# Moving the first unit's row-maximum rounds from the start of the attention block into the last group of the projection block

A Trainium2 kernel in raw Bass, reviewed for correctness before it was run.

## The reference

~~~python
import numpy as np
import jax
import jax.numpy as jnp
def _softmax(x, axis=-1):
    return jax.nn.softmax(x, axis=axis)
def _gelu(x):
    return jax.nn.gelu(x, approximate=True)
def _silu(x):
    return jax.nn.silu(x)
def _sigmoid(x):
    return jax.nn.sigmoid(x)
def _layernorm(x, axis=-1, eps=1e-05):
    m = jnp.mean(x, axis=axis, keepdims=True)
    v = jnp.var(x, axis=axis, keepdims=True)
    return (x - m) / jnp.sqrt(v + eps)
def _scatter_add(tgt, idx, src, axis=0):
    return tgt.at[idx].add(src)
def _segment_sum(src, seg, n):
    return jax.ops.segment_sum(src, seg, n)
kernel_name = 'mk_recurrent_d1_jaxref_r4_4f911b'
def setup_inputs(seed: int=0):
    np.random.seed(seed)
    _w = jnp.asarray
    def _L0_attn_setup():
        import jax, jax.numpy as jnp
        import numpy as np
        D_MODEL = 512
        N_HEADS = 16
        D_HEAD = D_MODEL // N_HEADS
        B, S = (2, 512)
        EPS = 1e-05
        def _mhsa(X, ln_g, ln_b, Wq, bq, Wk, bk, Wv, bv, Wo, bo):
            n_ctx = X.shape[-2]
            mu = jnp.mean(X, axis=-1, keepdims=True)
            var = jnp.mean(jnp.square(X - mu), axis=-1, keepdims=True)
            Xn = (X - mu) * jax.lax.rsqrt(var + EPS) * ln_g + ln_b
            def split_heads(t):
                return t.reshape(t.shape[:-1] + (N_HEADS, D_HEAD)).swapaxes(-2, -3)
            Q = split_heads(Xn @ Wq + bq)
            K = split_heads(Xn @ Wk + bk)
            V = split_heads(Xn @ Wv + bv)
            scores = jnp.einsum('bhqd,bhkd->bhqk', Q, K) / jnp.sqrt(jnp.float32(D_HEAD))
            causal = jnp.tril(jnp.ones((n_ctx, n_ctx), dtype=bool))
            scores = jnp.where(causal, scores, jnp.float32(-jnp.inf))
            A = jax.nn.softmax(scores, axis=-1)
            AV = jnp.einsum('bhqk,bhkd->bhqd', A, V)
            AV = AV.swapaxes(-2, -3).reshape(X.shape[:-1] + (D_MODEL,))
            return AV @ Wo + bo
        key = jax.random.key(seed)
        ks = jax.random.split(key, 10)
        sd = 1.0 / np.sqrt(D_MODEL)
        inp = {'X': jax.random.normal(ks[0], (B, S, D_MODEL), dtype=jnp.float32), 'ln_g': jnp.ones((D_MODEL,), jnp.float32), 'ln_b': jnp.zeros((D_MODEL,), jnp.float32), 'Wq': jax.random.uniform(ks[1], (D_MODEL, D_MODEL), jnp.float32, -sd, sd), 'bq': jax.random.uniform(ks[2], (D_MODEL,), jnp.float32, -sd, sd), 'Wk': jax.random.uniform(ks[3], (D_MODEL, D_MODEL), jnp.float32, -sd, sd), 'bk': jax.random.uniform(ks[4], (D_MODEL,), jnp.float32, -sd, sd), 'Wv': jax.random.uniform(ks[5], (D_MODEL, D_MODEL), jnp.float32, -sd, sd), 'bv': jax.random.uniform(ks[6], (D_MODEL,), jnp.float32, -sd, sd), 'Wo': jax.random.uniform(ks[7], (D_MODEL, D_MODEL), jnp.float32, -sd, sd), 'bo': jax.random.uniform(ks[8], (D_MODEL,), jnp.float32, -sd, sd)}
        return inp
    _L0_attn_in = _L0_attn_setup()
    def _L0_ffn_setup():
        import jax, jax.numpy as jnp
        import numpy as np
        B, S, D, H = (8, 1024, 512, 1280)
        def ternarize_weight(w):
            abs_mean = jnp.maximum(jnp.mean(jnp.abs(w)), 1e-05)
            thr = 0.7 * abs_mean
            one = jnp.ones((), dtype=w.dtype)
            q = jnp.where(w > thr, one, jnp.where(w < -thr, -one, jnp.zeros((), dtype=w.dtype)))
            return w + jax.lax.stop_gradient(q * abs_mean - w)
        key = jax.random.key(seed)
        k1, k2, k3 = jax.random.split(key, 3)
        x = jax.random.normal(k1, (B, S, D), dtype=jnp.float32)
        w_fc = jax.random.normal(k2, (H, D), dtype=jnp.float32) / np.sqrt(D).astype(np.float32)
        w_proj = jax.random.normal(k3, (D, H), dtype=jnp.float32) / np.sqrt(H).astype(np.float32)
        return {'x': x, 'w_fc': w_fc, 'w_proj': w_proj}
    _L0_ffn_in = _L0_ffn_setup()
    _d = {'L0_attn_X': _L0_attn_in['X'], 'L0_attn_ln_g': _L0_attn_in['ln_g'], 'L0_attn_ln_b': _L0_attn_in['ln_b'], 'L0_attn_Wq': _L0_attn_in['Wq'], 'L0_attn_bq': _L0_attn_in['bq'], 'L0_attn_Wk': _L0_attn_in['Wk'], 'L0_attn_bk': _L0_attn_in['bk'], 'L0_attn_Wv': _L0_attn_in['Wv'], 'L0_attn_bv': _L0_attn_in['bv'], 'L0_attn_Wo': _L0_attn_in['Wo'], 'L0_attn_bo': _L0_attn_in['bo'], 'L0_ffn_w_fc': _L0_ffn_in['w_fc'], 'L0_ffn_w_proj': _L0_ffn_in['w_proj']}
    _x0 = _d['L0_attn_X']
    _d['L0_attn_X'] = jax.random.normal(jax.random.fold_in(jax.random.key(seed), 1), (2, 2048, 512), dtype=_x0.dtype)
    del _x0
    return _d
def reference(L0_attn_X, L0_attn_ln_g, L0_attn_ln_b, L0_attn_Wq, L0_attn_bq, L0_attn_Wk, L0_attn_bk, L0_attn_Wv, L0_attn_bv, L0_attn_Wo, L0_attn_bo, L0_ffn_w_fc, L0_ffn_w_proj):
    def _L0_attn_ref(X, ln_g, ln_b, Wq, bq, Wk, bk, Wv, bv, Wo, bo):
        import jax, jax.numpy as jnp
        import numpy as np
        D_MODEL = 512
        N_HEADS = 16
        D_HEAD = D_MODEL // N_HEADS
        B, S = (2, 512)
        EPS = 1e-05
        def _mhsa(X, ln_g, ln_b, Wq, bq, Wk, bk, Wv, bv, Wo, bo):
            n_ctx = X.shape[-2]
            mu = jnp.mean(X, axis=-1, keepdims=True)
            var = jnp.mean(jnp.square(X - mu), axis=-1, keepdims=True)
            Xn = (X - mu) * jax.lax.rsqrt(var + EPS) * ln_g + ln_b
            def split_heads(t):
                return t.reshape(t.shape[:-1] + (N_HEADS, D_HEAD)).swapaxes(-2, -3)
            Q = split_heads(Xn @ Wq + bq)
            K = split_heads(Xn @ Wk + bk)
            V = split_heads(Xn @ Wv + bv)
            scores = jnp.einsum('bhqd,bhkd->bhqk', Q, K) / jnp.sqrt(jnp.float32(D_HEAD))
            causal = jnp.tril(jnp.ones((n_ctx, n_ctx), dtype=bool))
            scores = jnp.where(causal, scores, jnp.float32(-jnp.inf))
            A = jax.nn.softmax(scores, axis=-1)
            AV = jnp.einsum('bhqk,bhkd->bhqd', A, V)
            AV = AV.swapaxes(-2, -3).reshape(X.shape[:-1] + (D_MODEL,))
            return AV @ Wo + bo
        return _mhsa(X, ln_g, ln_b, Wq, bq, Wk, bk, Wv, bv, Wo, bo)
    def _L0_ffn_ref(x, w_fc, w_proj):
        import jax, jax.numpy as jnp
        import numpy as np
        B, S, D, H = (8, 1024, 512, 1280)
        def ternarize_weight(w):
            abs_mean = jnp.maximum(jnp.mean(jnp.abs(w)), 1e-05)
            thr = 0.7 * abs_mean
            one = jnp.ones((), dtype=w.dtype)
            q = jnp.where(w > thr, one, jnp.where(w < -thr, -one, jnp.zeros((), dtype=w.dtype)))
            return w + jax.lax.stop_gradient(q * abs_mean - w)
        h = jnp.einsum('bsd,hd->bsh', x, ternarize_weight(w_fc))
        h = jnp.square(jax.nn.relu(h))
        return jnp.einsum('bsh,dh->bsd', h, ternarize_weight(w_proj))
    x = L0_attn_X
    xn = _layernorm(x, axis=-1)
    s = _L0_attn_ref(xn, L0_attn_ln_g, L0_attn_ln_b, L0_attn_Wq, L0_attn_bq, L0_attn_Wk, L0_attn_bk, L0_attn_Wv, L0_attn_bv, L0_attn_Wo, L0_attn_bo)
    g = _silu(_L0_ffn_ref(xn, L0_ffn_w_fc, L0_ffn_w_proj))
    x = x + s * g
    return x
_drawn_inputs = setup_inputs
def setup_inputs(seed=0):
    import zlib
    import numpy as np
    out = dict(_drawn_inputs(seed))
    spreads = {'L0_attn_ln_g': (1.0, 0.6), 'L0_attn_ln_b': (0.0, 0.1)}
    factors = {'L0_attn_Wq': 5.392,
     'L0_attn_bq': 8.0,
     'L0_attn_Wk': 5.366,
     'L0_attn_bk': 8.0,
     'L0_attn_bv': 3.82}
    for name, (base, spread) in spreads.items():
        noise = np.random.default_rng([zlib.crc32(name.encode()), seed]).standard_normal(out[name].shape)
        drawn = base * np.exp(spread * noise) if base else spread * noise
        out[name] = jnp.asarray(drawn.astype(out[name].dtype))
    for name, factor in factors.items():
        out[name] = (out[name] * factor).astype(out[name].dtype)
    return out
~~~

## The kernel before

This version passed the check below.

Parts that the change does not touch are left out, as marked.

~~~python
from contextlib import ExitStack
import numpy as np
import concourse.bass as bass
from concourse import mybir
from concourse.alu_op_type import AluOpType as ALU
ACT = mybir.ActivationFunctionType
F32 = mybir.dt.float32
F16 = mybir.dt.float16
BF16 = mybir.dt.bfloat16
I32 = mybir.dt.int32
AX = mybir.AxisListType
P = 128
B, S, D = 2, 2048, 512
H, DH = 16, 32
HID = 1280
KT = D // P
HT = HID // P
NT = B * S // P
G = 512
JT = G // P
CH = S // G
UNITS = B * H
EPS = 1e-5
BIG = 1e30
VW = 2 * DH + 1
V_SHIFT = 2.0 ** -9
RMAX = bass.bass_isa.ReduceOp.max
Q, K, V, O = range(4)
class Steps:
    def __init__(self, eng, sem, base=0):
        self.eng, self.sem, self.base, self.n = eng, sem, base, 0
    def did(self, instruction):
        instruction.then_inc(self.sem, 1)
        self.n += 1
    def settle(self):
        self.eng.wait_ge(self.sem, self.base + self.n)
def bare(eng, sem):
    eng.sem_inc(sem)
def weights_block(nc, x, ins, kept):
    (ln_g, ln_b, wq, bq, wk, bk, wv, bv, wo, bo, w_fc, w_proj) = ins
    with ExitStack() as ctx:
        def sb(name, shape, dt):
            return ctx.enter_context(nc.sbuf_tensor(name, shape, dt))
        def sem(name):
            return ctx.enter_context(nc.semaphore(name))
# ... lines 46 to 68 left out
        tp = ctx.enter_context(nc.psum_tensor("w_tp", [P, 4, 512], F32))
        pb = ctx.enter_context(nc.psum_tensor("w_bias", [P, 512], F32))
        ps = ctx.enter_context(nc.psum_tensor("w_sum", [P, 512], F32))
        po = ctx.enter_context(nc.psum_tensor("w_obias", [P, 512], F32))
# ... lines 73 to 92 left out
        with nc.Block() as block:
# ... lines 94 to 155 left out
            def _(dve):
# ... lines 157 to 175 left out
                for m in range(3):
# ... lines 177 to 179 left out
                    own.settle()
                    nc.vector.tensor_reduce(amax[:, m:m + 1], wg[:, m], AX.XY, ALU.max, apply_absolute_value=True).then_inc(s_amax, 1)
                    if m:
                        scales(m - 1)
# ... lines 184 to 187 left out
                dve.wait_ge(ld_w[O], 16)
                nc.vector.tensor_reduce(amax[:, O:O + 1], wf[O][:], AX.XY, ALU.max, apply_absolute_value=True).then_inc(s_amax, 1)
                tail(2)
                scales(O)
# ... lines 192 to 219 left out
            def _(pe):
# ... lines 221 to 229 left out
                pe.wait_ge(s_pool, 8)
                nc.tensor.matmul(ps[:, 0:2], ones[:], asum[:], start=True, stop=True).then_inc(s_sum, 1)
                pe.wait_ge(s_ones, 6)
                pe.wait_ge(s_vbw, 1)
                pe.wait_ge(ld_w[O], 16)
                for k in range(KT):
                    last = nc.tensor.matmul(po[:], vb_wide[:, k], wf[O][:, k], start=(k == 0), stop=(k == KT - 1))
                last.then_inc(s_obias, 1)
                for n in range(20):
                    if n % 10 == 0:
                        pe.wait_ge(s_tern, n // 10 * 2 + 2)
                    if n >= 4:
                        pe.wait_ge(s_tc, n - 3)
                    for k in range(4):
                        for src, ident in ((fc_gt if n < 10 else pr_gt, kept["ident16"]), (fc_lt if n < 10 else pr_lt, minus16)):
                            tile_ = src[:, n, k * P:(k + 1) * P] if n < 10 else src[:, k, (n - 10) * P:(n - 9) * P]
                            last = nc.tensor.matmul(tp[:, n % 4, k * P:(k + 1) * P], tile_, ident[:],
                                                    start=(src in (fc_gt, pr_gt)), stop=(src in (fc_lt, pr_lt)))
                    last.then_inc(s_tp, 1)
T_PER, PJ_PER, QK_PER = 2 * JT, 3 * KT, 2 * KT
AFTER = 3
RING = 4
GROUPS = B * CH
def project_block(nc, x, qk_dram, xf_dram, kept):
    with ExitStack() as ctx:
        def sb(name, shape, dt):
            return ctx.enter_context(nc.sbuf_tensor(name, shape, dt))
        def sem(name):
            return ctx.enter_context(nc.semaphore(name))
# ... lines 259 to 276 left out
        tps = ctx.enter_context(nc.psum_tensor("tps", [P, RING, 512], F32))
        pjs = ctx.enter_context(nc.psum_tensor("pjs", [P, RING, 512], F32))
# ... lines 279 to 284 left out
        s_own = sem("s_own")
        s_t = sem("s_t")
        s_th, s_tt = sem("s_th"), sem("s_tt")
        s_pj = sem("s_pj")
        s_pa = sem("s_pa")
        s_ph = sem("s_ph")
        s_pt = sem("s_pt")
        st_qk = [sem(f"st_qk{r}") for r in range(RING)]
        st_xf = [sem(f"st_xf{u}") for u in range(2)]
        OWN_PER = 2 * JT + 2
        def groups(eng, body):
            with eng.Fori(0, CH - 1) as it:
                for u in range(2):
                    body(it * 2 + u, it, u, True)
            for u in range(2):
                body(GROUPS - 2 + u, CH - 1, u, u == 0)
        def nxt(it, u):
            return (it, 1) if u == 0 else (it + 1, 0)
        with nc.Block() as block:
            @block.sync
            def _(sp):
                for r in range(RING):
                    sp.sem_inc(st_qk[r], 32)
                for u in range(2):
                    sp.sem_inc(st_xf[u], 64)
                def load_x(it, u):
                    sp.dma_start(xin[:, u], x[u, bass.ds(it * G, G), :].rearrange("(j p) d -> p j d", p=P)).then_inc(ld_x[u], 16)
                def store_xf(it, u):
                    for h in range(2):
                        for part, src in enumerate((f_head, f_tail)):
                            sp.dma_start(xf_dram[bass.ds(it * 2 + (8 * u + h), 1), :, part],
                                         src[:, u, :, 256 * h:256 * (h + 1)]).then_inc(st_xf[u], 16)
                for u in range(2):
                    sp.sem_inc(ld_x[u], 16)
                sp.wait_ge(s_tt, T_PER)
                store_xf(0, 0)
                def body(g, it, u, more):
                    if more and not (isinstance(it, int) and it == CH - 1):
                        sp.wait_ge(s_xn, g * JT + JT)
                        load_x(it + 1, u)
                    for i in range(QK_PER):
                        sp.wait_ge(s_pt, g * PJ_PER + (RING + i + 1))
                        for part, src in enumerate((qk_head, qk_tail)):
                            first = 16 * u + 4 * (i % KT)
                            sp.dma_start(qk_dram[first:first + 4, i // KT, part, :, bass.ds(it * G, G)],
                                         src[:, i % RING]).then_inc(st_qk[i % RING], 16)
                    if more:
                        sp.wait_ge(s_tt, g * T_PER + 2 * T_PER)
                        store_xf(*nxt(it, u))
                groups(sp, body)
                for r in range(RING):
                    sp.wait_ge(st_qk[r], 32 + 32 * GROUPS * QK_PER // RING)
                for u in range(2):
                    sp.wait_ge(st_xf[u], 64 + 64 * CH)
            @block.gpsimd
            def _(pool):
# ... lines 341 to 355 left out
                nc.gpsimd.memset(v_all[:, :, :, 2 * DH:VW], 1.0).then_inc(s_ones, 1)
                def body(g, it, u, more):
                    if more:
                        norms(g + 1)
                        second(g + 1, False)
                    for i in range(QK_PER):
                        pool.wait_ge(s_pa, g * PJ_PER + (RING + i + 1))
                        pool.wait_ge(st_qk[i % RING], g * (32 * QK_PER // RING) + (32 * (i // RING) + 32))
                        bare(pool, s_bare)
                        nc.gpsimd.tensor_scalar(qk_head[:, i % RING], qk32[:, i % RING], 1.0, 0.0, ALU.mult, ALU.add).then_inc(s_ph, 1)
                groups(pool, body)
            @block.scalar
            def _(act):
                act.sem_inc(s_pa, RING)
                def head(g, i, it, u):
                    act.wait_ge(s_t, g * T_PER + (i + 1))
                    if i == 0:
                        act.wait_ge(st_xf[u], it * 64 + 64)
                    dst = f_head if i % 2 == 0 else a_head
                    nc.scalar.activation(dst[:, u, :, P * (i // 2):P * (i // 2 + 1)],
                                         tps[:, i % RING].rearrange("p (k n) -> p k n", k=KT), ACT.Copy).then_inc(s_th, 1)
                for i in range(T_PER):
                    head(0, i, 0, 0)
                def body(g, it, u, more):
                    for i in range(PJ_PER):
                        act.wait_ge(s_pj, g * PJ_PER + (i + 1))
                        if i < QK_PER:
                            act.wait_ge(s_pt, g * PJ_PER + (i + 1))
                            m, mt = divmod(i, KT)
                            nc.scalar.activation(qk32[:, i % RING], pjs[:, i % RING], ACT.Identity,
                                                 scale=kept["unscale"][:, m:m + 1],
                                                 bias=kept["qk_bias"][:, m, mt:mt + 1]).then_inc(s_pa, 1)
                        else:
                            nc.scalar.activation(v_all[:, H * u:H * (u + 1), bass.ds(it * JT + (i - QK_PER), 1), DH:2 * DH],
                                                 pjs[:, i % RING].rearrange("p (h a d) -> p h a d", a=1, h=H), ACT.Copy,
                                                 scale=V_SHIFT).then_inc(s_pa, 1)
                        if more and 0 <= i - AFTER < T_PER:
                            head(g + 1, i - AFTER, *nxt(it, u))
                groups(act, body)
            @block.vector
            def _(dve):
                dve.sem_inc(s_pt, RING)
                def norms(g, it, u, first):
                    own = Steps(dve, s_own, g * OWN_PER)
                    dve.wait_ge(ld_x[u], it * 16 + 16)
                    for j in range(JT):
                        own.did(nc.vector.bn_stats(st6[:, j], xin[:, u, j]))
                    own.settle()
                    bare(dve, s_bare)
                    for j in range(JT):
                        own.did(nc.vector.bn_aggr(mv[:, j], st6[:, j]))
                    own.settle()
                    nc.vector.tensor_scalar(va[:], mv[:, :, 1], EPS, None, ALU.add).then_inc(s_va, 1)
                    dve.wait_ge(s_r1, g + 1)
                    for j in range(JT):
                        if not first:
                            dve.wait_ge(s_t, g * T_PER + (2 * j + 1 - T_PER))
                            dve.wait_ge(s_xn2, g * JT + (j + 1 - JT))
# ... lines 414 to 429 left out
                for i in range(T_PER):
                    tail(0, i, 0)
                def body(g, it, u, more):
                    if more:
                        norms(g + 1, *nxt(it, u), False)
                    for i in range(PJ_PER):
                        if i < QK_PER:
                            dve.wait_ge(s_ph, g * QK_PER + (i + 1))
                            nc.vector.tensor_tensor(qk_tail[:, i % RING], qk32[:, i % RING], qk_head[:, i % RING],
                                                    ALU.subtract).then_inc(s_pt, 1)
                        else:
                            dve.wait_ge(s_pa, g * PJ_PER + (RING + i + 1))
                            vt = v_all[:, H * u:H * (u + 1), bass.ds(it * JT + (i - QK_PER), 1), :].rearrange("p h a d -> p (h a) d")
                            nc.vector.scalar_tensor_tensor(vt[:, :, 0:DH], pjs[:, i % RING].rearrange("p (h d) -> p h d", h=H),
                                                           V_SHIFT, vt[:, :, DH:2 * DH], ALU.mult, ALU.subtract).then_inc(s_pt, 1)
                        if more and 0 <= i - AFTER < T_PER:
                            tail(g + 1, i - AFTER, nxt(it, u)[1])
                groups(dve, body)
            @block.tensor
            def _(pe):
                def transpose(g, i, first):
                    j = i // 2
                    pe.wait_ge(s_xn if i % 2 == 0 else s_xn2, g * JT + (j + 1))
                    if not (first and i < RING):
                        pe.wait_ge(s_tt, g * T_PER + (i + 1 - RING))
                    src = xn if i % 2 == 0 else xn2
                    for k in range(KT):
                        last = nc.tensor.transpose(tps[:, i % RING, k * P:(k + 1) * P], src[:, j, k * P:(k + 1) * P],
                                                   kept["ident32"][:])
                    last.then_inc(s_t, 1)
                for i in range(T_PER):
                    transpose(0, i, True)
                wh, wt = kept["w_head"], kept["w_tail"]
                def body(g, it, u, more):
                    pe.wait_ge(s_tt, g * T_PER + T_PER)
                    for i in range(PJ_PER):
                        pe.wait_ge(s_pa, g * PJ_PER + (i + 1))
                        pe.wait_ge(s_pt, g * PJ_PER + (i + 1))
                        m, mt = divmod(i, KT)
                        for k in range(KT):
# ... lines 470 to 473 left out
                            else:
                                pairs = [(a_head[:, u, k, ws], wh[:, m, k]), (a_head[:, u, k, ws], wt[:, m, k]),
                                         (a_tail[:, u, k, ws], wh[:, m, k])]
                            for n, (a, b) in enumerate(pairs):
                                last = nc.tensor.matmul(pjs[:, i % RING], a, b, start=(k == 0 and n == 0),
                                                        stop=(k == KT - 1 and n == 2))
                        last.then_inc(s_pj, 1)
                        if more and 0 <= i - AFTER < T_PER:
                            transpose(g + 1, i - AFTER, False)
                groups(pe, body)
QB = S // P
NG = S // G
LAG = 5
TAIL_LAG = LAG - 2
HD_RING, TL_RING, W_RING = 8, 5, 5
SHIFT = HD_RING
AV_CREDIT = 4
MX_LEAD = 28
POOL_SHARE = (0.45, 0.6)
P_SHIFT = 10
SCALE = DH ** -0.5
FT = 2 * P
def attention_steps():
    steps = []
    for g in range(NG):
        for j in range(0, JT * (g + 1), 2):
            parts, at = [], 0
            for key in (j, j + 1):
                q0 = max(0, key - JT * g) * P
                parts.append((key, q0, at))
                at += G - q0
            steps.append((g, parts, at))
    return steps
def maximum_rounds():
    return [(i, c, min(G, (i + 1) * P - c * G)) for i in range(QB) for c in range(i // JT + 1)]
STEPS, ROUNDS = attention_steps(), maximum_rounds()
NS = len(STEPS)
NR = len(ROUNDS)
assert NR == 2 * NS
POOL_COLS = [[int(cols * share) // 32 * 32 for _, _, cols in STEPS] for share in POOL_SHARE]
F1_AT = {1 + 2 * m: m for m in range(HT)}
F2_AT = {22 + c: (0, c) for c in range(5)} | {30 + c: (1, c) for c in range(5)}
def attend_block(nc, qk_dram, xf_dram, gate_dram, kept):
    with ExitStack() as ctx:
        def sb(name, shape, dt):
            return ctx.enter_context(nc.sbuf_tensor(name, shape, dt))
        def sem(name):
            return ctx.enter_context(nc.semaphore(name))
        q_mx = [sb(f"q_mx{u}", [P, S], F16) for u in range(2)]
        k_mx = [sb(f"k_mx{u}", [P, S], F16) for u in range(2)]
        q_st = [sb(f"q_st{u}", [P, S], F16) for u in range(2)]
        k_st = [sb(f"k_st{u}", [P, S], F16) for u in range(2)]
        w32 = sb("w32", [P, W_RING, 2 * G], F32)
        w_hd = sb("w_hd", [P, HD_RING, 2 * G], F16)
        w_tl = sb("w_tl", [P, TL_RING, 2 * G], F16)
        v_st = sb("v_st", [P, 2, QB, VW], F16)
        mx = sb("mx", [P, NG, QB], F32)
        mm = sb("mm", [P, QB], F32)
        mneg = sb("mneg", [P, QB], F32)
        m_ht = sb("m_ht", [P, 2, QB], F16)
        m_rows = sb("m_rows", [2 * QB, P], F16)
        o_raw = sb("o_raw", [P, 2, QB, VW], F32)
        rden = sb("rden", [P, QB], F32)
        xf = sb("xf", [P, 2, KT, FT], F16)
        r32 = sb("r32", [P, 2, FT], F32)
        s_hd = sb("s_hd", [P, HT, FT], F16)
        s_tl = sb("s_tl", [P, HT, FT], F16)
        g32 = sb("g32", [P, 2, D], F32)
        st_ps = ctx.enter_context(nc.psum_tensor("st_ps", [P, 2, 2 * G], F32))
        mx_ps = ctx.enter_context(nc.psum_tensor("mx_ps", [P, 2, G], F32))
        av_ps = ctx.enter_context(nc.psum_tensor("av_ps", [P, G], F32))
        ff_ps = ctx.enter_context(nc.psum_tensor("ff_ps", [P, D], F32))
# ... lines 546 to 581 left out
        PAIRS = UNITS // 2
        N2 = 2 * NS
        def place(it, n):
            return it * 2 + n // NS, (n // NS) % 2, it + n // N2, n % NS
        def split_done(eng, count):
            eng.wait_ge(s_tlp, count)
            eng.wait_ge(s_tld, count)
        def exists(it, n):
            return not (isinstance(it, int) and it * N2 + n >= UNITS * NS)
        def before(it, n, k):
            return isinstance(it, int) and it * N2 + n < k
        def pairs(eng, body):
            with eng.Fori(0, PAIRS - 1) as it:
                body(it)
            body(PAIRS - 1)
        def all_steps(eng, step):
            for n in range(SHIFT):
                step(0, n)
            with eng.Fori(0, PAIRS - 1) as it:
                for n in range(SHIFT, SHIFT + N2):
                    step(it, n)
            for n in range(SHIFT, N2):
                step(PAIRS - 1, n)
        with nc.Block() as block:
            @block.sync
            def _(sp):
                for u in range(2):
                    sp.sem_inc(st_g[u], 16)
                def load_operands(unit, q_to, k_to, semaphore):
                    src = qk_dram[bass.ds(unit, 1)]
                    hd_tl = lambda m: src[:, m].rearrange("a t d s -> (a t d) s")
                    hd = lambda m: src[:, m, 0].rearrange("a d s -> (a d) s")
                    sp.dma_start(q_to[0:64, :], hd_tl(0)).then_inc(semaphore, 16)
                    sp.dma_start(q_to[64:96, :], hd(0)).then_inc(semaphore, 16)
                    sp.dma_start(k_to[0:32, :], hd(1)).then_inc(semaphore, 16)
                    sp.dma_start(k_to[32:96, :], hd_tl(1)).then_inc(semaphore, 16)
                def store_rows(unit, u):
                    sp.wait_ge(s_row, unit + 1)
                    for t in range(2):
                        sp.dma_start(q_st[u][96 + t:97 + t, :].rearrange("a (i c) -> a i c", i=QB),
                                     m_rows[QB * t:QB * (t + 1), :]).then_inc(ld_mr[u], 16)
                load_operands(0, q_mx[0], k_mx[0], ld_mx[0])
                load_operands(1, q_mx[1], k_mx[1], ld_mx[1])
                load_operands(0, q_st[0], k_st[0], ld_st[0])
                sp.dma_start(xf[:], xf_dram[0]).then_inc(ld_xf, 16)
                store_rows(0, 0)
                def store_gates(it):
                    for t in range(2):
                        sp.wait_ge(s_ga, it * 2 + (t + 2))
                        sp.dma_start(gate_dram[bass.ds(it * 2 + t, 1)].rearrange("a p d -> (a p) d"), g32[:, t]).then_inc(st_g[t], 16)
                def body(it):
                    last = isinstance(it, int)
                    for u in range(2):
                        unit = it * 2 + u
                        if not last:
                            load_operands(unit + 2, q_mx[u], k_mx[u], ld_mx[u])
                        if not (last and u == 1):
                            sp.wait_ge(s_st, unit * NS + 1)
                            load_operands(unit + 1, q_st[1 - u], k_st[1 - u], ld_st[1 - u])
                            store_rows(unit + 1, 1 - u)
                        if not last and u == 0:
                            sp.wait_ge(s_f1, it * HT + HT)
                            sp.dma_start(xf[:], xf_dram[bass.ds(it + 1, 1)].rearrange("a p t k n -> (a p) t k n")).then_inc(ld_xf, 16)
                    store_gates(it)
                pairs(sp, body)
# ... lines 647 to 649 left out
            def _(pe):
# ... lines 651 to 653 left out
                def scores(it, n):
                    unit, u, nth_pair, s = place(it, n)
                    g, parts, _ = STEPS[s]
                    if s == 0:
                        pe.wait_ge(ld_st[u], nth_pair * 64 + 64)
                        pe.wait_ge(ld_mr[u], nth_pair * 32 + 32)
                    if not before(it, n, 2):
                        pe.wait_ge(s_exp, unit * NS + (s - 1))
                    for key, q0, at in parts:
                        out = st_ps[:, n % 2, at:at + G - q0]
                        kt = k_st[u][0:98, key * P:(key + 1) * P]
                        diagonal = key >= JT * g
                        last = nc.tensor.matmul(out, kt, q_st[u][0:98, g * G + q0:(g + 1) * G], start=True, stop=not diagonal)
                        if diagonal:
                            last = nc.tensor.matmul(out[:, 0:P], kept["identb"][:], kept["mask_kq"][:], start=False, stop=True)
                    last.then_inc(s_st, 1)
                def maxima(unit, u, nth_pair, r):
                    if r == 0:
                        pe.wait_ge(ld_mx[u], nth_pair * 64 + 64)
                    if not (isinstance(unit, int) and unit == 0 and r < 2):
                        pe.wait_ge(s_mr, unit * NR + r)
                    if r == 2 and not (isinstance(unit, int) and unit == 0):
                        pe.wait_ge(s_row, unit)
                    i, c, w = ROUNDS[r]
                    diagonal = c == i // JT
                    out = mx_ps[:, r % 2, 0:w]
                    last = nc.tensor.matmul(out, q_mx[u][0:96, i * P:(i + 1) * P], k_mx[u][0:96, c * G:c * G + w],
                                            start=True, stop=not diagonal)
                    if diagonal:
                        last = nc.tensor.matmul(out[:, w - P:w], kept["identb"][:], kept["mask_qk"][:], start=False, stop=True)
                    last.then_inc(s_mx, 1)
                def transpose_maxima(unit, follows):
                    pe.wait_ge(s_mh, unit + 1)
                    pe.wait_ge(s_mr, unit * NR + (NR + follows))
                    nc.tensor.transpose(mx_ps[0:2 * QB, 0, 0:P // 2].bitcast(F16), m_ht[:].rearrange("p t i -> p (t i)"),
                                        kept["ident16"][:]).then_inc(s_tm, 1)
                def weighted(it, n):
                    unit, u, _, s = place(it, n)
                    g, parts, _ = STEPS[s]
                    if s == 0:
                        pe.wait_ge(s_vs, unit + 1)
                    if parts[0][0] == 0:
                        pe.wait_ge(s_avc, unit * NG + (g + 1))
                    split_done(pe, unit * NS + (s + 1))
                    for key, q0, at in parts:
# ... lines 699 to 717 left out
                def outward(it, t, c):
# ... lines 719 to 721 left out
                        pe.wait_ge(s_sl, it * HT + (2 * c + 4))
                    elif c == 0:
                        pe.wait_ge(s_ga, it * 2 + 2)
                    for m in (2 * c, 2 * c + 1):
                        for w in (s_hd, s_tl):
                            last = nc.tensor.matmul(ff_ps[:], w[:, m, t * P:(t + 1) * P], kept["proj_T"][:, m],
                                                    start=(m == 0 and w is s_hd), stop=(m == HT - 1 and w is s_tl))
                    if c == 4:
                        last.then_inc(s_f2, 1)
                for r in range(NR):
                    maxima(0, 0, 0, r)
                maxima(1, 1, 0, 0)
                maxima(1, 1, 0, 1)
                transpose_maxima(0, 2)
                pe.wait_ge(s_set, NG + 1)
                for n in range(1, MX_LEAD - NS):
                    maxima(1, 1, 0, 2 * n)
                    maxima(1, 1, 0, 2 * n + 1)
                    if n <= LAG:
                        scores(0, n - 1)
                def step(it, n):
                    pair, m = it + n // N2, n % N2
                    if exists(it, n + LAG):
                        scores(it, n + LAG)
                    ahead = exists(it, n + MX_LEAD)
                    unit, u, nth_pair, s = place(it, n + MX_LEAD)
                    if ahead:
                        maxima(unit, u, nth_pair, 2 * s)
                    weighted(it, n)
                    if ahead:
# ... lines 752 to 805 left out
            def _(pool):
# ... lines 807 to 835 left out
                def step(it, n):
# ... lines 837 to 839 left out
                    if m in F1_AT:
                        square(pair, F1_AT[m])
                    if s == 2 and not before(it, n, NS):
                        unit, u, _, _ = place(it, n)
                        normalise(unit - 1, 1 - u)
                all_steps(pool, step)
                normalise(UNITS - 1, 1)
            @block.vector
            def _(dve):
                dve.sem_inc(s_mr, 1)
                dve.sem_inc(s_ot, 2)
                dve.sem_inc(s_ga, 1)
                for c in range(1, NG):
                    nc.vector.memset(mx[:, c, 0:JT * c], -BIG).then_inc(s_set, 1)
                for k in k_st:
                    nc.vector.memset(k[96:98, :], 256.0).then_inc(s_set, 1)
                dve.wait_ge(s_set, NG + 1)
                def reduce(unit, r):
                    dve.wait_ge(s_mx, unit * NR + (r + 1))
                    i, c, w = ROUNDS[r]
                    nc.vector.tensor_reduce(mx[:, c, i:i + 1], mx_ps[:, r % 2, 0:w], AX.X, ALU.max).then_inc(s_mr, 1)
                def split_maxima(unit):
                    dve.wait_ge(s_mr, unit * NR + (NR + 1))
                    nc.vector.tensor_reduce(mm[:], mx[:].rearrange("p c i -> p i c"), AX.X, ALU.max).then_inc(s_m, 1)
                    dve.wait_ge(s_m, unit * 3 + 1)
                    nc.vector.tensor_scalar(mneg[:], mm[:], -1.0 / 256, float(P_SHIFT * np.log(2.0) / SCALE / 256),
                                            ALU.mult, ALU.add).then_inc(s_m, 1)
                    dve.wait_ge(s_m, unit * 3 + 2)
                    nc.vector.tensor_copy(m_ht[:, 0], mneg[:]).then_inc(s_m, 1)
                    dve.wait_ge(s_m, unit * 3 + 3)
                    nc.vector.tensor_tensor(m_ht[:, 1], mneg[:], m_ht[:, 0], ALU.subtract).then_inc(s_mh, 1)
                def copy_rows(unit, u, nth_pair):
                    dve.wait_ge(s_tm, unit + 1)
                    if not (isinstance(unit, int) and unit == 0):
                        v, p = (1 - u), (nth_pair if u == 1 else nth_pair - 1)
                        dve.wait_ge(ld_mr[v], p * 32 + 32)
                    nc.vector.tensor_copy(m_rows[:], mx_ps[0:2 * QB, 0, 0:P // 2].bitcast(F16)).then_inc(s_row, 1)
                def place_v(unit, u):
                    bare(dve, s_bare)
                    nc.vector.tensor_copy(v_st[:, u], v_all[:, bass.ds(unit, 1)].rearrange("p a i v -> p (a i) v")).then_inc(s_vs, 1)
                def tail(it, n):
                    unit, u, _, s = place(it, n)
# ... lines 882 to 888 left out
                def reciprocals(unit, u):
                    dve.wait_ge(s_avc, unit * NG + (NG + 1))
                    nc.vector.reciprocal(rden[:], o_raw[:, u, :, 2 * DH]).then_inc(s_rd, 1)
                def split_output(unit, u):
                    dve.wait_ge(s_on, unit + 1)
                    at = v_all[:, bass.ds(unit, 1)].rearrange("p a i v -> p (a i) v")
                    o = o_raw[:, u, :, 0:DH]
                    bare(dve, s_bare)
                    nc.vector.tensor_copy(at[:, :, 0:DH], o).then_inc(s_oh, 1)
                    dve.wait_ge(s_oh, unit + 1)
                    nc.vector.tensor_tensor(at[:, :, DH:2 * DH], o, at[:, :, 0:DH], ALU.subtract).then_inc(s_ot, 1)
                def gate(it, t):
                    dve.wait_ge(s_e, it * 2 + (t + 1))
                    nc.vector.scalar_tensor_tensor(g32[:, t], g32[:, t], 1.0, ff_ps[:], ALU.add, ALU.mult).then_inc(s_ga, 1)
                for r in range(NR):
                    reduce(0, r)
                split_maxima(0)
                reduce(1, 0)
                reduce(1, 1)
                copy_rows(0, 0, 0)
                place_v(0, 0)
                for n in range(1, MX_LEAD - NS):
                    reduce(1, 2 * n)
                    reduce(1, 2 * n + 1)
                    if n <= TAIL_LAG:
                        tail(0, n - 1)
                def step(it, n):
                    pair, m, s = it + n // N2, n % N2, n % NS
                    unit, u, _, _ = place(it, n)
                    ahead = exists(it, n + MX_LEAD)
                    mx_unit, _, _, mx_s = place(it, n + MX_LEAD)
                    if ahead:
                        reduce(mx_unit, 2 * mx_s)
                    if exists(it, n + TAIL_LAG):
                        tail(it, n + TAIL_LAG)
# ... lines 924 to 942 left out
def finish_block(nc, x, out, gate_dram, kept):
    RX = 4
    with ExitStack() as ctx:
        def sb(name, shape, dt):
            return ctx.enter_context(nc.sbuf_tensor(name, shape, dt))
        def sem(name):
            return ctx.enter_context(nc.semaphore(name))
# ... lines 950 to 956 left out
        tps = ctx.enter_context(nc.psum_tensor("o_tp", [P, 2, 2, D], F16))
        pso = ctx.enter_context(nc.psum_tensor("o_pj", [P, 2, D], F32))
# ... lines 959 to 968 left out
        TURNS = QB // 2
        def turns(eng, body):
            with eng.Fori(0, TURNS - 1) as j:
                for r in range(RX):
# ... lines 973 to 975 left out
        with nc.Block() as block:
            @block.sync
            def _(sp):
                for r in range(RX):
                    sp.sem_inc(st[r], 16)
                def load(j, r):
                    sp.dma_start(xt[:, r], x[r % 2, bass.ds(j * (2 * P) + r // 2 * P, P), :]).then_inc(ld[r], 16)
                    sp.dma_start(gt[:, r], gate_dram[bass.ds(j * 2 + (QB * (r % 2) + r // 2), 1)]
                                 .rearrange("a p d -> (a p) d")).then_inc(ld[r], 16)
                for r in range(RX):
                    load(0, r)
                def body(j, r, ahead):
                    sp.wait_ge(s_y3, j * RX + (r + 3))
                    sp.dma_start(out[r % 2, bass.ds(j * (2 * P) + r // 2 * P, P), :], y3[:, r]).then_inc(st[r], 16)
                    if not isinstance(j, int):
                        load(j + 1, r)
# ... lines 992 to 1079 left out
def build(nc, X, ln_g, ln_b, Wq, bq, Wk, bk, Wv, bv, Wo, bo, w_fc, w_proj, out):
    with ExitStack() as ctx:
        def sb(name, shape, dt):
            return ctx.enter_context(nc.sbuf_tensor(name, shape, dt))
# ... lines 1084 to 1092 left out
        )
        qk_dram = nc.dram_tensor("qk_split", (UNITS, 2, 2, DH, S), F16, kind="Internal").ap()
        xf_dram = nc.dram_tensor("xf_split", (NT // 2, P, 2, KT, 2 * P), F16, kind="Internal").ap()
        with ExitStack() as c2:
            kept["w_head"] = c2.enter_context(nc.sbuf_tensor("w_head", [P, 3, KT, D], F16))
            kept["w_tail"] = c2.enter_context(nc.sbuf_tensor("w_tail", [P, 3, KT, D], F16))
            kept["xin"] = c2.enter_context(nc.sbuf_tensor("xin", [P, 2, JT, D], F32))
            weights_block(nc, X, (ln_g, ln_b, Wq, bq, Wk, bk, Wv, bv, Wo, bo, w_fc, w_proj), kept)
            kept["v_all"] = ctx.enter_context(nc.sbuf_tensor("v_all", [P, UNITS, S // P, VW], F16, side="right"))
            project_block(nc, X, qk_dram, xf_dram, kept)
        gate_dram = nc.dram_tensor("gate", (NT, P, D), F32, kind="Internal").ap()
        attend_block(nc, qk_dram, xf_dram, gate_dram, kept)
        finish_block(nc, X, out, gate_dram, kept)
_INS = ["L0_attn_X", "L0_attn_ln_g", "L0_attn_ln_b", "L0_attn_Wq", "L0_attn_bq", "L0_attn_Wk", "L0_attn_bk", "L0_attn_Wv",
        "L0_attn_bv", "L0_attn_Wo", "L0_attn_bo", "L0_ffn_w_fc", "L0_ffn_w_proj"]
def kernel(**inputs):
    import concourse.bacc as _bacc
    from concourse.bass_utils import run_bass_kernel_spmd as _run
    nc = _bacc.Bacc("TRN2", target_bir_lowering=False, num_devices=1)
    arrays, args = {}, []
    for name in _INS:
        a = np.ascontiguousarray(inputs[name])
        arrays[f"in_{name}"] = a
        args.append(nc.dram_tensor(f"in_{name}", a.shape, mybir.dt.from_np(a.dtype), kind="ExternalInput").ap())
    out = nc.dram_tensor("out_0", (B, S, D), F32, kind="ExternalOutput").ap()
# ... lines 1118 to 1121 left out
~~~

## The change

The attention block used to begin with forty score-and-maximum rounds for unit 0 before anything else could start. Unit 0's Q and K are complete once group 6 of the projection block is stored, so the change loads them into the idle `f_head[:, 0]` and `f_tail[:, 0]` and spreads the forty rounds over the last group's projections, using the idle `tps` banks. The maxima go into a shared `kept["mx"]`. The attention block pre-counts those rounds on its semaphores and starts directly with splitting, transposing and copying unit 0's maxima.

~~~diff
--- before.py
+++ after.py
@@ -245,8 +245,32 @@
                             tile_ = src[:, n, k * P:(k + 1) * P] if n < 10 else src[:, k, (n - 10) * P:(n - 9) * P]
                             last = nc.tensor.matmul(tp[:, n % 4, k * P:(k + 1) * P], tile_, ident[:],
                                                     start=(src in (fc_gt, pr_gt)), stop=(src in (fc_lt, pr_lt)))
                     last.then_inc(s_tp, 1)
+QB = S // P
+NG = S // G
+def maximum_rounds():
+    return [(i, c, min(G, (i + 1) * P - c * G)) for i in range(QB) for c in range(i // JT + 1)]
+ROUNDS = maximum_rounds()
+NR = len(ROUNDS)
+def load_score_operands(eng, qk_dram, unit, q_to, k_to, semaphore):
+    src = qk_dram[bass.ds(unit, 1)]
+    hd_tl = lambda m: src[:, m].rearrange("a t d s -> (a t d) s")
+    hd = lambda m: src[:, m, 0].rearrange("a d s -> (a d) s")
+    eng.dma_start(q_to[0:64, :], hd_tl(0)).then_inc(semaphore, 16)
+    eng.dma_start(q_to[64:96, :], hd(0)).then_inc(semaphore, 16)
+    eng.dma_start(k_to[0:32, :], hd(1)).then_inc(semaphore, 16)
+    eng.dma_start(k_to[32:96, :], hd_tl(1)).then_inc(semaphore, 16)
+def round_scores(nc, bank, q, k, kept, r):
+    i, c, w = ROUNDS[r]
+    diagonal = c == i // JT
+    last = nc.tensor.matmul(bank[:, 0:w], q[0:96, i * P:(i + 1) * P], k[0:96, c * G:c * G + w], start=True, stop=not diagonal)
+    if diagonal:
+        last = nc.tensor.matmul(bank[:, w - P:w], kept["identb"][:], kept["mask_qk"][:], start=False, stop=True)
+    return last
+def round_maximum(nc, bank, mx, r):
+    i, c, w = ROUNDS[r]
+    return nc.vector.tensor_reduce(mx[:, c, i:i + 1], bank[:, 0:w], AX.X, ALU.max)
 T_PER, PJ_PER, QK_PER = 2 * JT, 3 * KT, 2 * KT
 AFTER = 3
 RING = 4
 GROUPS = B * CH
@@ -290,8 +314,15 @@
         s_ph = sem("s_ph")
         s_pt = sem("s_pt")
         st_qk = [sem(f"st_qk{r}") for r in range(RING)]
         st_xf = [sem(f"st_xf{u}") for u in range(2)]
+        q_mx, k_mx = f_head[:, 0].rearrange("p k n -> p (k n)"), f_tail[:, 0].rearrange("p k n -> p (k n)")
+        mx = kept["mx"]
+        ld_mx = sem("ld_mx_first")
+        s_unset = sem("s_unset")
+        s_mx, s_mr = sem("s_mx_first"), sem("s_mr_first")
+        def rounds_after(i):
+            return range(NR * max(i - 1, 0) // (PJ_PER - 2), min(NR, NR * i // (PJ_PER - 2)))
         OWN_PER = 2 * JT + 2
         def groups(eng, body):
             with eng.Fori(0, CH - 1) as it:
                 for u in range(2):
@@ -321,8 +352,13 @@
                 def body(g, it, u, more):
                     if more and not (isinstance(it, int) and it == CH - 1):
                         sp.wait_ge(s_xn, g * JT + JT)
                         load_x(it + 1, u)
+                    if not more:
+                        for r in range(RING):
+                            sp.wait_ge(st_qk[r], 32 + 32 * (GROUPS - 1) * QK_PER // RING)
+                        sp.wait_ge(st_xf[0], 64 + 64 * CH)
+                        load_score_operands(sp, qk_dram, 0, q_mx, k_mx, ld_mx)
                     for i in range(QK_PER):
                         sp.wait_ge(s_pt, g * PJ_PER + (RING + i + 1))
                         for part, src in enumerate((qk_head, qk_tail)):
                             first = 16 * u + 4 * (i % KT)
@@ -394,8 +430,11 @@
                 groups(act, body)
             @block.vector
             def _(dve):
                 dve.sem_inc(s_pt, RING)
+                for c in range(1, NG):
+                    nc.vector.memset(mx[:, c, 0:JT * c], -BIG).then_inc(s_unset, 1)
+                dve.wait_ge(s_unset, NG - 1)
                 def norms(g, it, u, first):
                     own = Steps(dve, s_own, g * OWN_PER)
                     dve.wait_ge(ld_x[u], it * 16 + 16)
                     for j in range(JT):
@@ -443,8 +482,12 @@
                             nc.vector.scalar_tensor_tensor(vt[:, :, 0:DH], pjs[:, i % RING].rearrange("p (h d) -> p h d", h=H),
                                                            V_SHIFT, vt[:, :, DH:2 * DH], ALU.mult, ALU.subtract).then_inc(s_pt, 1)
                         if more and 0 <= i - AFTER < T_PER:
                             tail(g + 1, i - AFTER, nxt(it, u)[1])
+                        if not more:
+                            for r in rounds_after(i):
+                                dve.wait_ge(s_mx, r + 1)
+                                round_maximum(nc, tps[:, r % RING], mx, r).then_inc(s_mr, 1)
                 groups(dve, body)
             @block.tensor
             def _(pe):
                 def transpose(g, i, first):
@@ -479,11 +522,16 @@
                                                         stop=(k == KT - 1 and n == 2))
                         last.then_inc(s_pj, 1)
                         if more and 0 <= i - AFTER < T_PER:
                             transpose(g + 1, i - AFTER, False)
+                        if not more:
+                            for r in rounds_after(i):
+                                if r == 0:
+                                    pe.wait_ge(ld_mx, 64)
+                                if r >= RING:
+                                    pe.wait_ge(s_mr, r + 1 - RING)
+                                round_scores(nc, tps[:, r % RING], q_mx, k_mx, kept, r).then_inc(s_mx, 1)
                 groups(pe, body)
-QB = S // P
-NG = S // G
 LAG = 5
 TAIL_LAG = LAG - 2
 HD_RING, TL_RING, W_RING = 8, 5, 5
 SHIFT = HD_RING
@@ -503,13 +551,10 @@
                 parts.append((key, q0, at))
                 at += G - q0
             steps.append((g, parts, at))
     return steps
-def maximum_rounds():
-    return [(i, c, min(G, (i + 1) * P - c * G)) for i in range(QB) for c in range(i // JT + 1)]
-STEPS, ROUNDS = attention_steps(), maximum_rounds()
+STEPS = attention_steps()
 NS = len(STEPS)
-NR = len(ROUNDS)
 assert NR == 2 * NS
 POOL_COLS = [[int(cols * share) // 32 * 32 for _, _, cols in STEPS] for share in POOL_SHARE]
 F1_AT = {1 + 2 * m: m for m in range(HT)}
 F2_AT = {22 + c: (0, c) for c in range(5)} | {30 + c: (1, c) for c in range(5)}
@@ -526,9 +571,9 @@
         w32 = sb("w32", [P, W_RING, 2 * G], F32)
         w_hd = sb("w_hd", [P, HD_RING, 2 * G], F16)
         w_tl = sb("w_tl", [P, TL_RING, 2 * G], F16)
         v_st = sb("v_st", [P, 2, QB, VW], F16)
-        mx = sb("mx", [P, NG, QB], F32)
+        mx = kept["mx"]
         mm = sb("mm", [P, QB], F32)
         mneg = sb("mneg", [P, QB], F32)
         m_ht = sb("m_ht", [P, 2, QB], F16)
         m_rows = sb("m_rows", [2 * QB, P], F16)
@@ -607,21 +652,15 @@
             def _(sp):
                 for u in range(2):
                     sp.sem_inc(st_g[u], 16)
                 def load_operands(unit, q_to, k_to, semaphore):
-                    src = qk_dram[bass.ds(unit, 1)]
-                    hd_tl = lambda m: src[:, m].rearrange("a t d s -> (a t d) s")
-                    hd = lambda m: src[:, m, 0].rearrange("a d s -> (a d) s")
-                    sp.dma_start(q_to[0:64, :], hd_tl(0)).then_inc(semaphore, 16)
-                    sp.dma_start(q_to[64:96, :], hd(0)).then_inc(semaphore, 16)
-                    sp.dma_start(k_to[0:32, :], hd(1)).then_inc(semaphore, 16)
-                    sp.dma_start(k_to[32:96, :], hd_tl(1)).then_inc(semaphore, 16)
+                    load_score_operands(sp, qk_dram, unit, q_to, k_to, semaphore)
                 def store_rows(unit, u):
                     sp.wait_ge(s_row, unit + 1)
                     for t in range(2):
                         sp.dma_start(q_st[u][96 + t:97 + t, :].rearrange("a (i c) -> a i c", i=QB),
                                      m_rows[QB * t:QB * (t + 1), :]).then_inc(ld_mr[u], 16)
-                load_operands(0, q_mx[0], k_mx[0], ld_mx[0])
+                sp.sem_inc(ld_mx[0], 64)
                 load_operands(1, q_mx[1], k_mx[1], ld_mx[1])
                 load_operands(0, q_st[0], k_st[0], ld_st[0])
                 sp.dma_start(xf[:], xf_dram[0]).then_inc(ld_xf, 16)
                 store_rows(0, 0)
@@ -669,20 +708,12 @@
                     last.then_inc(s_st, 1)
                 def maxima(unit, u, nth_pair, r):
                     if r == 0:
                         pe.wait_ge(ld_mx[u], nth_pair * 64 + 64)
-                    if not (isinstance(unit, int) and unit == 0 and r < 2):
-                        pe.wait_ge(s_mr, unit * NR + r)
-                    if r == 2 and not (isinstance(unit, int) and unit == 0):
+                    pe.wait_ge(s_mr, unit * NR + r)
+                    if r == 2:
                         pe.wait_ge(s_row, unit)
-                    i, c, w = ROUNDS[r]
-                    diagonal = c == i // JT
-                    out = mx_ps[:, r % 2, 0:w]
-                    last = nc.tensor.matmul(out, q_mx[u][0:96, i * P:(i + 1) * P], k_mx[u][0:96, c * G:c * G + w],
-                                            start=True, stop=not diagonal)
-                    if diagonal:
-                        last = nc.tensor.matmul(out[:, w - P:w], kept["identb"][:], kept["mask_qk"][:], start=False, stop=True)
-                    last.then_inc(s_mx, 1)
+                    round_scores(nc, mx_ps[:, r % 2], q_mx[u], k_mx[u], kept, r).then_inc(s_mx, 1)
                 def transpose_maxima(unit, follows):
                     pe.wait_ge(s_mh, unit + 1)
                     pe.wait_ge(s_mr, unit * NR + (NR + follows))
                     nc.tensor.transpose(mx_ps[0:2 * QB, 0, 0:P // 2].bitcast(F16), m_ht[:].rearrange("p t i -> p (t i)"),
@@ -727,14 +758,13 @@
                             last = nc.tensor.matmul(ff_ps[:], w[:, m, t * P:(t + 1) * P], kept["proj_T"][:, m],
                                                     start=(m == 0 and w is s_hd), stop=(m == HT - 1 and w is s_tl))
                     if c == 4:
                         last.then_inc(s_f2, 1)
-                for r in range(NR):
-                    maxima(0, 0, 0, r)
+                pe.sem_inc(s_mx, NR)
+                transpose_maxima(0, 0)
                 maxima(1, 1, 0, 0)
                 maxima(1, 1, 0, 1)
-                transpose_maxima(0, 2)
-                pe.wait_ge(s_set, NG + 1)
+                pe.wait_ge(s_set, 2)
                 for n in range(1, MX_LEAD - NS):
                     maxima(1, 1, 0, 2 * n)
                     maxima(1, 1, 0, 2 * n + 1)
                     if n <= LAG:
@@ -845,20 +875,17 @@
                 all_steps(pool, step)
                 normalise(UNITS - 1, 1)
             @block.vector
             def _(dve):
-                dve.sem_inc(s_mr, 1)
+                dve.sem_inc(s_mr, NR + 1)
                 dve.sem_inc(s_ot, 2)
                 dve.sem_inc(s_ga, 1)
-                for c in range(1, NG):
-                    nc.vector.memset(mx[:, c, 0:JT * c], -BIG).then_inc(s_set, 1)
                 for k in k_st:
                     nc.vector.memset(k[96:98, :], 256.0).then_inc(s_set, 1)
-                dve.wait_ge(s_set, NG + 1)
+                dve.wait_ge(s_set, 2)
                 def reduce(unit, r):
                     dve.wait_ge(s_mx, unit * NR + (r + 1))
-                    i, c, w = ROUNDS[r]
-                    nc.vector.tensor_reduce(mx[:, c, i:i + 1], mx_ps[:, r % 2, 0:w], AX.X, ALU.max).then_inc(s_mr, 1)
+                    round_maximum(nc, mx_ps[:, r % 2], mx, r).then_inc(s_mr, 1)
                 def split_maxima(unit):
                     dve.wait_ge(s_mr, unit * NR + (NR + 1))
                     nc.vector.tensor_reduce(mm[:], mx[:].rearrange("p c i -> p i c"), AX.X, ALU.max).then_inc(s_m, 1)
                     dve.wait_ge(s_m, unit * 3 + 1)
@@ -899,14 +926,12 @@
                     nc.vector.tensor_tensor(at[:, :, DH:2 * DH], o, at[:, :, 0:DH], ALU.subtract).then_inc(s_ot, 1)
                 def gate(it, t):
                     dve.wait_ge(s_e, it * 2 + (t + 1))
                     nc.vector.scalar_tensor_tensor(g32[:, t], g32[:, t], 1.0, ff_ps[:], ALU.add, ALU.mult).then_inc(s_ga, 1)
-                for r in range(NR):
-                    reduce(0, r)
                 split_maxima(0)
+                copy_rows(0, 0, 0)
                 reduce(1, 0)
                 reduce(1, 1)
-                copy_rows(0, 0, 0)
                 place_v(0, 0)
                 for n in range(1, MX_LEAD - NS):
                     reduce(1, 2 * n)
                     reduce(1, 2 * n + 1)
@@ -1098,8 +1123,9 @@
             kept["w_tail"] = c2.enter_context(nc.sbuf_tensor("w_tail", [P, 3, KT, D], F16))
             kept["xin"] = c2.enter_context(nc.sbuf_tensor("xin", [P, 2, JT, D], F32))
             weights_block(nc, X, (ln_g, ln_b, Wq, bq, Wk, bk, Wv, bv, Wo, bo, w_fc, w_proj), kept)
             kept["v_all"] = ctx.enter_context(nc.sbuf_tensor("v_all", [P, UNITS, S // P, VW], F16, side="right"))
+            kept["mx"] = ctx.enter_context(nc.sbuf_tensor("mx", [P, NG, QB], F32, side="right"))
             project_block(nc, X, qk_dram, xf_dram, kept)
         gate_dram = nc.dram_tensor("gate", (NT, P, D), F32, kind="Internal").ap()
         attend_block(nc, qk_dram, xf_dram, gate_dram, kept)
         finish_block(nc, X, out, gate_dram, kept)
~~~

## The check

The check is the build for the chip, then a run in the instruction-level simulator with its race detector on. The run must end, and the outputs must be finite and agree with the reference within bounds. The ways it can end:

A. it passes
B. a data race: two accesses to the same memory (SBUF, PSUM or DRAM) that nothing orders, a PSUM bank conflict among them
C. a semaphore race: a wait that different increments can meet, or an increment or clear that is not ordered with a wait and can change what the wait sees
D. deadlock or hang: instructions wait on each other for ever, whether the build finds the cycle, the simulator stops, or the run times out
E. NaN or inf turns up in an output or on the way
F. wrong values: finite, but they differ from the reference by more than the check allows
G. a read of memory that was never written or still holds another tile's data, or an access out of bounds
H. the build refuses the kernel: no space, an operand or instruction that the hardware rules do not allow, or a check of the builder such as low-precision accumulation
I. the chip stops the program with an error

## The review, before the run

**Projection block: operand buffers.** The last body is g = 7 (batch 1), so unit 0 is complete after g = 6.
- SP waits for `st_qk[r]` at 32 + 32·7·8/4 = 480. That equals every increment issued so far, so unit 0's DRAM rows have landed. The g = 7 stores go to units 16 to 31, which are disjoint.
- `st_xf[0]` at 64 + 64·4 = 320 covers all four stores out of `f_head[:, 0]` and `f_tail[:, 0]`. Those stores followed `s_tt`, so the DVE reads are finished too.
- The visible V pairs read `a_head`/`a_tail`. The QK pairs are left out but presumably do the same.
- Each view is 4·512 = 2048 fp16 columns, which equals S.

**Projection block: rounds.** NR = 40 and PJ_PER − 2 = 10, so `rounds_after(i)` gives four rounds for each i from 1 to 10 and none for 0 and 11. All forty run once.
- PE enters the body after `s_tt` covers every group 7 tail, so the `tps` banks have no readers left.
- Reuse is guarded by `pe.wait_ge(s_mr, r + 1 - RING)`, and the reduce is guarded by `s_mx`.

**Deadlock.** The PE rounds after item i need only DVE's rounds after item i − 1. SP issues the loads without blocking and then goes on to the stores that Pool needs. No cycle appears.

**mx.** The three memsets are waited for with `s_unset`. They fill exactly the entries that no round writes. The tensor stays allocated on the right side into the attention block. It adds 256 bytes to the projection block, whose space is tight but probably sufficient.

**Masks.** `identb` and `mask_qk` are now read one block earlier. Their setup is not visible. The weights block is the likely place.

**Attention block: counts.** `ld_mx[0]` starts at 64, and unit 2's load brings it to the 128 that PE awaits. `s_mx` starts at 40, so `reduce(1, 0)` waits for 41. `s_mr` starts at 41, so `split_maxima(0)` passes. `s_set` now expects 2, matching the two `k_st` memsets.

**Attention block: `mx_ps` bank 0.** This place deserves the least trust. The old PE prologue ran rounds 0 and 1 of unit 1 and then `transpose_maxima(0, 2)`. The next write to bank 0 was round 2, and `if r == 2: pe.wait_ge(s_row, unit)` held it until `copy_rows` had read the transpose.

The new order is `transpose_maxima(0, 0)`, `maxima(1, 1, 0, 0)`, `maxima(1, 1, 0, 1)`. The transpose writes `mx_ps[0:2 * QB, 0, 0:P // 2]`, which is bank 0, partitions 0 to 31, fp32 columns 0 to 63. Round 0 of unit 1 writes `bank[:, 0:w]` with w = 128, also in bank 0, because r % 2 = 0.

Round 0 waits only for:
- `ld_mx[1]` at 64, an unrelated load;
- `s_mr` at 1·40 + 0 = 40, already met by `dve.sem_inc(s_mr, NR + 1)` at the start of the block.

The `s_row` wait still stands at r == 2, two rounds too late. PE therefore issues the transpose and may follow it at once with the matmul into the same bank.

On DVE, `copy_rows(0, 0, 0)` waits for `s_tm` and reads those bytes. Nothing orders that read before PE's next write. Swapping `copy_rows` ahead of `reduce(1, 0)` on DVE does not help, because `reduce(1, 0)` comes after the offending write. The Trainium skill's PSUM page says PE and VectorE must not touch one bank and quadrant at the same time.

If the matmul wins, `m_rows` holds raw score bits and unit 0's softmax shifts are garbage. The race detector should stop the run first. Guarding round 0 of unit 1 with `s_row`, or keeping the old order, would close it.

Later units should be safe if the omitted step code keeps transposing after round 1, as the unchanged r == 2 guard implies.

**Numerics.** The matmuls, masks and reductions are the same as before.

Chances: A 6%, B 85%, C 2%, D 1%, E 1%, F 2%, G 1%, H 2%, I 0%.

Forecast: B

## The result

The version failed with a data race.

~~~text
PsumBankConflict: PSUM bank conflict (core 0): DVE READ(mx_ps) and the earlier PE WRITE(mx_ps) both use PSUM bank 4, partitions 0-31, and nothing orders them: the earlier instruction is PE instruction #1679 and engine DVE is only synchronized with PE instructions through #1678. Two engines may not access one 2048-byte PSUM bank within the same 32-partition quadrant at the same time, reads included and whether or not their bytes overlap (here partitions 0-127 on PE and 0-31 on DVE): the bank is one single-ported RAM per partition and the hardware does not arbitrate. On trn2 the NEFF runs to completion and NRT reports TRAINIUM_NC_ERROR_TYPE_PSUM_COLLISION (NRT_EXEC_COMPLETED_WITH_ERR, code 1004), a colliding read can return corrupted data and a colliding Activation or DVE write is mostly dropped; measured for every pairing of a PE write, an Activation read or write and a DVE read or write in one block, clean across quadrants and across banks. Order the two with a semaphore wait, or put them on different banks. (neuron-cc's scheduler fences such pairs, in a pass concourse does not run; Tile serializes the accesses to each PSUM bank.)
Prior Instruction I-3444 :  PE Matmult wait:S[s_mr]>=40 out=[dt.float32@mx_ps_set:[[1024, 128], [1, 128]]] in=[dt.float16@k_mx1_set:[[2048, 96], [1, 128]], dt.float16@q_mx1_set:[[2048, 96], [1, 128]]] start_tensor_calc=True stop_tensor_calc=False tile_size=(128, 128) tile_position=(0, 0) 
Current Instruction I-7315 : DVE TensorCopy wait:S[s_tm]>=1 out=[dt.float16@m_rows_set:[[128, 32], [1, 128]]] in=[dt.float16@mx_ps_set:[[2048, 32], [1, 128]]]  update:S[s_row]++1
~~~

## The repair

A later version passed the same check. Against the failing version:

~~~diff
--- before.py
+++ after.py
@@ -755,18 +755,19 @@
                         pe.wait_ge(s_ga, it * 2 + 2)
                     for m in (2 * c, 2 * c + 1):
                         for w in (s_hd, s_tl):
                             last = nc.tensor.matmul(ff_ps[:], w[:, m, t * P:(t + 1) * P], kept["proj_T"][:, m],
                                                     start=(m == 0 and w is s_hd), stop=(m == HT - 1 and w is s_tl))
                     if c == 4:
                         last.then_inc(s_f2, 1)
                 pe.sem_inc(s_mx, NR)
                 transpose_maxima(0, 0)
+                pe.wait_ge(s_row, 1)
                 maxima(1, 1, 0, 0)
                 maxima(1, 1, 0, 1)
                 pe.wait_ge(s_set, 2)
                 for n in range(1, MX_LEAD - NS):
                     maxima(1, 1, 0, 2 * n)
                     maxima(1, 1, 0, 2 * n + 1)
                     if n <= LAG:
                         scores(0, n - 1)
                 def step(it, n):
~~~

## Why

The fault is a PSUM bank used again before its reader is done. It lies in the first lines of the PE part of the attention block:

- `transpose_maxima(0, 0)`
- `maxima(1, 1, 0, 0)`

Both write the first bank of `mx_ps`. The transpose writes `mx_ps[0:2 * QB, 0, 0:P // 2]`, which is partitions 0 to 31. Round 0 of unit 1 writes `mx_ps[:, r % 2]` with r = 0 and w = 128, which is all 128 partitions. The bytes overlap as well as the bank. The message calls it bank 4, which fits `st_ps` taking four banks before it.

Between the two writes DVE has to read the transpose, in `copy_rows(0, 0, 0)`. That read waits for `s_tm` at 1 and announces its end on `s_row`. Round 0 does not wait for `s_row`. Its waits, and the place where `maxima` does wait for `s_row`, are these:

- `ld_mx[1]` at 64, which is a load;
- `s_mr` at 1·40 + 0 = 40, which `dve.sem_inc(s_mr, NR + 1)` has already put at 41;
- `s_row` only under `if r == 2:`, two rounds later.

The message matches this. The prior instruction is a Matmult with `wait:S[s_mr]>=40`, operands `k_mx1` and `q_mx1`, 128 columns, and a start without a stop. In `maxima` the value 40 arises only for unit 1 and r = 0, and that round is diagonal, so its first matmul does not stop. The current instruction is the TensorCopy into `m_rows` with `wait:S[s_tm]>=1`. DVE is synchronized with PE "only" through #1678, the instruction before that matmul. This agrees with the transpose being the last thing `s_tm` tells DVE about.

Before the change the order was safe. Rounds 0 and 1 of unit 1 came first, and `transpose_maxima(0, 2)` waited for `s_mr` at 42, that is 1 + 40 + 1, so `reduce(1, 0)` had emptied the bank. The next writer of the bank was round 2, which is where the `s_row` wait stands. Moving the transpose ahead of round 0 made round 0 the next writer, and the guard did not move with it. Beyond the preset, the `s_mr` credits count reductions only. The preset, which is all that round 0's wait needs, says nothing about the copy of the transposed rows.

The repair is one line, `pe.wait_ge(s_row, 1)`, between the transpose and round 0. Only `copy_rows(0, 0, 0)` can bring `s_row` to 1 at that point, so PE's write now follows DVE's read. This is a cure: it adds the missing order rather than hiding the pair from the check.

The new wait depends on a part of the change already in the failing version, the move of `copy_rows(0, 0, 0)` ahead of `reduce(1, 0)` on DVE. With the old DVE order, `reduce(1, 0)` would stand before `copy_rows` and wait for `s_mx` at 41. PE would raise that count only after the new `s_row` wait, and the two would block each other (not run).

Round 1 of unit 1 goes to the other bank of `mx_ps` and needed no guard of its own. The `s_row` wait at r == 2 of unit 1 becomes redundant.

The rest of the move was not at fault: the rounds in the projection block, the shared `mx` and the preset counts. The repaired version keeps all of it and passes. The evidence does not show what values the racing version would have produced.

## On a chip

It would endanger a chip run too: the Trainium skill's PSUM page reports that a PE write and a VectorE read of one bank and quadrant at the same time raise `PSUM_COLLISION` (status 1004), and that colliding reads mostly return wrong data. Even without an exact overlap in time, the code lets the matmul overwrite the transposed maxima before they are copied, which would give unit 0 wrong softmax shifts. No chip run is shown.

## The review in hindsight

The review named the fault and the letter. The deciding step was to list round 0's waits with numbers, "`s_mr` at 1·40 + 0 = 40, already met by `dve.sem_inc(s_mr, NR + 1)`", and to see that "the `s_row` wait still stands at r == 2, two rounds too late". It also checked that the swap on DVE does not order PE's write, and its first suggested fix is the repair that was made.

One point could have gone further. The review says of the swap of `copy_rows` and `reduce(1, 0)` that it "does not help" and why, but not that its own fix needs it. It does not cure the race, but the `s_row` guard at round 0 needs it, because with the old DVE order that guard would block both engines. No run of its other suggestion, keeping the old order together with the move, is shown. It would have to restore the orders on both engines and the argument 2 of `transpose_maxima` together.

## What to carry to other kernels

When a one-off use of a ring bank, such as a transpose, is moved among the regular rounds, find the new next writer of that bank and check that its waits cover the one-off reader. The ring's ordinary credits may count only the ordinary readers, and a preset count may already satisfy the waits on them. A guard tied to a fixed round index must move with the use it protects. Before adding the wait, check that the reader stands on its engine ahead of anything that needs the delayed writer.
